# A change to a kernel

A Trainium2 kernel in raw Bass. Each change is traced through the code before it is run; then its result is given, and at the end why.

## The inputs

From the reference program:

~~~python
kernel_name = 'mk_vit_tower_d2_tok_img768_r4_b35e6d'
~~~

The reference program's inputs, by name, type and shape:

~~~text
x: float32 [16, 96, 96, 3]
L0_tok_W_proj: float32 [768, 192]
L0_tok_b_proj: float32 [192]
L0_tok_cls_token: float32 [1, 1, 192]
L0_tok_pos_embedding: float32 [37, 192]
L0_attn_ln1_g: float32 [192]
L0_attn_ln1_b: float32 [192]
L0_attn_Wq: float32 [192, 192]
L0_attn_bq: float32 [192]
L0_attn_Wk: float32 [192, 16]
L0_attn_bk: float32 [16]
L0_attn_Wv: float32 [192, 16]
L0_attn_bv: float32 [16]
L0_attn_ln2_g: float32 [192]
L0_attn_ln2_b: float32 [192]
L0_attn_Wg: float32 [192, 8]
L0_attn_bg: float32 [8]
L0_attn_W1: float32 [8, 192, 768]
L0_attn_b1: float32 [8, 768]
L0_attn_W2: float32 [8, 768, 192]
L0_attn_b2: float32 [8, 192]
L0_ffn_w1: float32 [192, 96]
L0_ffn_b1: float32 [96]
L0_ffn_w2: float32 [96, 8]
L0_ffn_b2: float32 [8]
L0_ffn_down_w: float32 [8, 192, 256]
L0_ffn_down_b: float32 [8, 256]
L0_ffn_up_w: float32 [8, 256, 192]
L0_ffn_gamma: float32 [192]
L0_ffn_beta: float32 [192]
L1_attn_w_qkv: float32 [192, 576]
L1_attn_w_proj: float32 [192, 192]
L1_attn_b_proj: float32 [192]
L1_attn_temperature: float32 [12, 1, 1]
L1_ffn_slots: float32 [64, 192]
L1_ffn_scale: float32 [64]
L1_ffn_fc1_weight: float32 [64, 192, 768]
L1_ffn_fc1_bias: float32 [64, 768]
L1_ffn_fc2_weight: float32 [64, 768, 192]
L1_ffn_fc2_bias: float32 [64, 192]
L1_ffn_norm_weight: float32 [192]
~~~

## The kernel

This version passes the check below. Parts that the changes do not touch are left out, as marked.

~~~python
from contextlib import ExitStack
import numpy as np
import concourse.bass as bass
from concourse import mybir
F32 = mybir.dt.float32
ALU = mybir.AluOpType
ACT = mybir.ActivationFunctionType
X = mybir.AxisListType.X
B, IMG, PATCH, CH = 16, 96, 16, 3
D = 192
KH = D // 2
S = (IMG // PATCH) ** 2 + 1
NTOK = B * S
IPT = 3
TR = IPT * S
TT = -(-B // IPT)
NPAD = TR * TT
LAST = NTOK - (TT - 1) * TR
NH = NTOK // 2
HEADS, HD = 12, 16
HH = HEADS // 2
HW = HH * S
NE = 8
FF = 768
FT = FF // 128
DZ = 256
ZT = DZ // 128
SLOTS = 64
GS = 8
NG = SLOTS // GS
QP = GS // 2
WP = IMG // PATCH
ROW = PATCH * CH
PDIM = PATCH * ROW
KT = PDIM // KH
LN_EPS = 1e-5
CONSTS = {}
# ... lines 38 to 42 left out
NCONST = _at
def constant_table():
    c = np.zeros((128, NCONST), np.float32)
    def put(name, a):
        lo, hi = CONSTS[name]
        c[: a.shape[0], lo:hi] = a
# ... lines 49 to 65 left out
def bcast(ap, axis, n):
    ap = ap.unsqueeze(axis)
    shape = list(ap.shape)
    shape[axis] = n
    return ap.broadcast_to(shape)
def vit_tower(nc, w, consts, out):
    with ExitStack() as ctx:
        def sb(name, shape):
            return ctx.enter_context(nc.sbuf_tensor(name, shape, F32))
        sems = {}
        def sem(name):
            if name not in sems:
                sems[name] = ctx.enter_context(nc.semaphore(name))
            return sems[name]
        ps = ctx.enter_context(nc.psum_tensor("ps", [128, 8, 512], F32))
# ... lines 81 to 85 left out
        at = [0, 0]
        def carve(which, parts, n):
            lo = at[which]
            at[which] = lo + n
            assert at[which] <= QP * 3 * FF
            return (wa, wb)[which][0:parts, lo:lo + n]
# ... lines 92 to 96 left out
        xin = carve(1, B * WP, PATCH * IMG * CH).rearrange("p (r v c) -> p r v c", r=PATCH, v=WP)
        patT = carve(1, KH, KT * B * 36).rearrange("p (k n) -> p k n", k=KT)
        at[1] = 0
        vrep = carve(1, TR, B * D).rearrange("p (b d) -> p b d", b=B)
        kblk = carve(1, KH, 2 * 2 * 2 * HW).rearrange("p (u c i n) -> p u c i n", u=2, c=2, i=2)
        vblk = carve(1, TR, 2 * 2 * 4 * 48).rearrange("p (u i g n) -> p u i g n", u=2, i=2, g=4)
        qT = carve(1, KH, 2 * NPAD).rearrange("p (c n) -> p c n", c=2)
        kT = carve(1, KH, 2 * NPAD).rearrange("p (c n) -> p c n", c=2)
        at[1] = 0
        hT = carve(1, 128, FT * NPAD).rearrange("p (m n) -> p m n", m=FT)
        ohT = carve(1, 128, NPAD)
        zT = hT[:, 0:ZT, :]
        rT = hT[0:KH, ZT, :]
        cst = sb("cst", [128, NCONST])
        def const(name, parts=128):
            lo, hi = CONSTS[name]
            return cst[0:parts, lo:hi]
# ... lines 114 to 119 left out
        slots = sb("slots", [SLOTS, D])
        slsc = sb("slsc", [SLOTS, 1])
        lnv = sb("lnv", [KH, 4, 2])
        nw = sb("nw", [TR, D])
        st = sb("st", [TR, TT, 6])
        mv = sb("mv", [TR, TT, 2])
        rs = sb("rs", [TR, 8])
        ve = sb("ve", [TR, 8])
        m6 = sb("m6", [TR, 4, TT])
        sst = sb("sst", [SLOTS, 12])
        fb1 = sb("fb1", [128, 2, FF])
        fb2 = sb("fb2", [128, 2, D])
        shared = sb("shared", [128, 8540])
        used = [0]
        def share(parts, *dims):
            n = int(np.prod(dims))
            lo = used[0]
            used[0] += n
            assert used[0] <= 8540, used[0]
            v = shared[0:parts, lo:lo + n]
            names = "abcd"[:len(dims)]
            if len(dims) > 1:
                v = v.rearrange(f"p ({' '.join(names)}) -> p {' '.join(names)}", **dict(zip(names, dims)))
            return v
# ... lines 144 to 160 left out
        gamma = share(TR, D)
        beta = share(TR, D)
        wqkv1 = share(KH, 2, 3 * D)
        wpr1 = share(KH, 2, D)
        bpr1 = share(TR, D)
        temp = share(128, HEADS)
        dmask = share(128, HEADS, S)
        rtmp = share(TR, TT, D)
        used[0] -= TT * D
        sc = share(128, 2, HEADS * S)
        pT = share(TR, 2, 512)
        ob = share(128, 2, D)
        mx = share(128, 2, HEADS)
        den = share(128, 2, HEADS)
        lg = share(TR, TT, NE)
        key = share(TR, TT, NE)
# ... lines 177 to 179 left out
        used[0] = 0
# ... lines 181 to 184 left out
        hid = share(128, FF)
# ... lines 186 to 191 left out
        disp = cmT[0:SLOTS, :]
        def load(eng, dst, src, name):
            eng.dma_start(dst, src).then_inc(sem(name), 16)
        def rowb(v, n):
            return v.unsqueeze(0).broadcast_to([n, v.shape[0]])
# ... lines 197 to 207 left out
        def moe_load(sp, u, e):
            load(sp, w1r[:, u], w1d[e], f"ld_w1_{u}")
            load(sp, b1r[:, u], b1d[e], f"ld_w1_{u}")
            load(sp, w2r[:, u], w2d[e], f"ld_w2_{u}")
        def ffn_load(sp, u, e):
            load(sp, downr[:, u], downd[e], f"ld_down_{u}")
            load(sp, downb[:, u], downbd[e], f"ld_down_{u}")
            load(sp, upr[:, u], upd[e], f"ld_up_{u}")
        def fc1_load(sp, u, q, g):
            load(sp, fc1[:, u, q * 3 * FF:(q + 1) * 3 * FF], fc1d[g, q], f"ld_fc1_{u}_{q}")
        def fc2_load(sp, u, q, g):
            for s in (2 * q, 2 * q + 1):
                load(sp, fc2[:, u, s * FT * D:(s + 1) * FT * D], fc2d[g, s], f"ld_fc2_{u}_{q}")
        def bias_load(sp, u, g):
            load(sp, fb1[0:GS, u], fb1d[g], f"ld_fb_{u}")
            load(sp, fb2[0:GS, u], fb2d[g], f"ld_fb_{u}")
        def replicate_v(sp):
            sp.wait_ge(sem("v_ready"), TT)
            for r in range(IPT):
                n = TT if r == 0 else TT - 1
                for g in range(IPT):
                    sp.dma_start(vrep[S * g:S * g + S, r:r + IPT * (n - 1) + 1:IPT, :],
                                 a[S * r:S * r + S, 0:n, :]).then_inc(sem("vrep"), 16)
        def gather_heads(sp):
            for j in range(B // 2):
                sp.wait_ge(sem("o_ready"), j + 1)
                for i in range(2):
                    b = 2 * j + i
                    sp.dma_start(t[S * (b % IPT):S * (b % IPT) + S, b // IPT, :],
                                 ob[64 * i:64 * i + S, j % 2, :]).then_inc(sem(f"gather{j % 2}"), 16)
        def rows_of(k):
            buf = (a, t)[k // 2 % 2][0:KH].rearrange("p x y -> p (x y)")
            return buf[:, (k % 2) * 576:(k % 2) * 576 + 576].rearrange("p (v r c) -> p v r c", v=WP, r=2)
        def emb_out(m, n):
            return xT[:, m, 0:NTOK].rearrange("p (b s) -> p b s", s=S)[:, :, 1:S]\
                .rearrange("p b (y x) -> p b y x", y=WP)[:, :, :, 3 * n:3 * n + 3]
        def emb_in(m, n):
            return ps[0:KH, 4 + 2 * m + n, 0:288].rearrange("p (x b y) -> p b y x", x=3, b=B)
        def hid_out(k, par):
            return hidT[:, 3 * k:3 * k + 3, par, :].rearrange("p m (q two b) -> p m q two b", q=QP, two=2)[:, :, :, par, :]
        def hid_in(k, par):
            return ps[:, 3 + k, 0:384].rearrange("p (m q two b) -> p m q two b", m=3, q=QP, two=2)[:, :, :, par, :]
        NORM = {n: i for i, n in enumerate(("in0", "ln1", "ln2", "ffn", "u", "ln3", "tok0", "tok"))}
        ROOT = {n: i for i, n in enumerate(("slots", "in0", "ln1", "ln2", "ffn", "u", "ln3", "tok0", "ms_a", "ms_x"))}
        TURN = {n: i for i, n in enumerate(("ln1", "ln2", "ffn", "ln3", "proj", "tok"))}
        PAIRS = B // 2
        block = ctx.enter_context(nc.Block())
        @block.sync
        def _(sp):
# ... lines 257 to 314 left out
                fc1_load(sp, 1, q, 1)
            replicate_v(sp)
            gather_heads(sp)
            sp.wait_ge(sem("o_mm"), PAIRS)
            for q in range(QP):
                fc2_load(sp, 1, q, 1)
            with sp.Fori(0, NG // 2 - 1) as g2:
# ... lines 322 to 336 left out
            sp.wait_ge(sem("stored"), 32)
        def embed(pe, mm, k):
            for v in range(2):
                pe.wait_ge(sem(f"patches_copied{v}"), k + 1)
            for m in range(2):
                for n in range(2):
                    ins = mm(ps[0:KH, 4 + 2 * m + n, 0:288], wproj[:, k, KH * m:KH * m + KH],
                             patT[:, k, 288 * n:288 * n + 288], k == 0, k == KT - 1)
                    if k == KT - 1:
                        ins.then_inc(sem("emb_mm"), 1)
        @block.tensor
        def _(pe):
            idn = ident
            def mm(o, l, r, start=True, stop=True, **k):
                return pe.matmul(o, l, r, start=start, stop=stop, **k)
            def to_features(name, src):
                for j in range(TT // 2):
                    for i in range(2):
                        tt = 2 * j + i
                        pe.wait_ge(sem("rows"), TT * NORM[name] + tt + 1)
                        for c in range(2):
                            ins = pe.transpose(ps[0:KH, j, 256 * c + TR * i:256 * c + TR * i + TR],
                                               src[:, tt, KH * c:KH * c + KH], idn[0:TR, 0:TR])
                    ins.then_inc(sem("tp"), 1)
            def attention():
                def scores(j):
                    pe.wait_ge(sem("kblk"), j + 1)
                    if j >= 2:
                        pe.wait_ge(sem("s_read"), j - 1)
                    for c in range(2):
                        for i in range(2):
                            b = 2 * j + i
                            ins = mm(ps[64 * i:64 * i + 64, j % 2, HW * c:HW * c + HW],
                                     qT[:, c, S * b:S * b + 64], kblk[:, j % 2, c, i, :])
                    ins.then_inc(sem("s_mm"), 1)
                scores(0)
                for j in range(B // 2):
                    if j + 1 < B // 2:
                        scores(j + 1)
                    pe.wait_ge(sem("exp"), j + 1)
                    if j >= 2:
                        pe.wait_ge(sem("pT"), j - 1)
                    for g in range(4):
                        ins = pe.transpose(ps[0:TR, 2 + j % 2, 128 * g:128 * g + 128],
                                           sc[:, j % 2, TR * g:TR * g + TR], idn)
                    ins.then_inc(sem("pT_mm"), 1)
                    pe.wait_ge(sem("pT"), j + 1)
                    pe.wait_ge(sem("vblk"), j + 1)
                    if j >= 2:
                        pe.wait_ge(sem("o_ready"), j - 1)
                    for g in range(4):
                        for i in range(2):
                            ins = mm(ps[64 * i:64 * i + 64, 4 + j % 2, 48 * g:48 * g + 48],
                                     pT[:, j % 2, 128 * g + 64 * i:128 * g + 64 * i + 64],
                                     vblk[:, j % 2, i, g, :])
                    ins.then_inc(sem("o_mm"), 1)
            pe.wait_ge(sem("ld_cst"), 16)
            pe.wait_ge(sem("ld_wproj"), 16)
# ... lines 395 to 422 left out
            to_features("ln1", t)
            pe.wait_ge(sem("cols"), 3 * TURN["ln1"] + 3)
            pe.wait_ge(sem("ld_att0"), 16 * N_ATT0)
            W3 = D + 2 * HD
# ... lines 427 to 432 left out
            to_features("ln2", t)
            pe.wait_ge(sem("cols"), 3 * TURN["ln2"] + 3)
            for tt in range(TT):
                for k in range(2):
# ... lines 437 to 474 left out
            to_features("ffn", a)
            pe.wait_ge(sem("cols"), 3 * TURN["ffn"] + 3)
            for n in range(2):
                for k in range(2):
# ... lines 479 to 507 left out
            to_features("ln3", t)
            pe.wait_ge(sem("cols"), 3 * TURN["ln3"] + 3)
            for tt in range(TT):
                for k in range(2):
# ... lines 512 to 527 left out
            for u in range(2):
                pe.wait_ge(sem(f"gather{u}"), 16 * PAIRS)
            for j in range(TT // 2):
                for i in range(2):
# ... lines 532 to 535 left out
            pe.wait_ge(sem("cols"), 3 * TURN["proj"] + 3)
# ... lines 537 to 542 left out
            to_features("tok", t)
            pe.wait_ge(sem("cols"), 3 * TURN["tok"] + 3)
            pe.wait_ge(sem("slT"), 1)
            for n in range(2):
# ... lines 547 to 574 left out
            with pe.Fori(0, NG // 2) as g2:
                for u in range(2):
# ... lines 577 to 594 left out
                    ins.then_inc(sem("cm_tp"), 1)
                    pe.wait_ge(sem("hid"), g * 2 + 2)
                    pe.wait_ge(sem("cmT"), g * 2 + 2)
                    for m in range(FT):
# ... lines 599 to 618 left out
            def __init__(self, eng, name):
                self.eng, self.sem, self.n = eng, sem(name), 0
            def __call__(self, ins):
                self.n += 1
                ins.then_inc(self.sem, 1)
                self.eng.wait_ge(self.sem, self.n)
        @block.vector
        def _(dve):
            step = Steps(dve, "dve_step")
            def stats(src):
                for tt in range(TT):
                    ins = dve.bn_stats(st[:, tt, :], src[:, tt, :])
                step(ins)
                for tt in range(TT):
                    ins = dve.bn_aggr(mv[:, tt, :], st[:, tt, :])
                return ins
            def normalise(name, src, dst):
                stats(src).then_inc(sem("var"), 1)
                dve.wait_ge(sem("rstd"), ROOT[name] + 1)
                for tt in range(TT):
                    dve.tensor_scalar(dst[:, tt, :], src[:, tt, :], mv[:, tt, 0:1], rs[:, tt:tt + 1],
                                      ALU.subtract, ALU.mult).then_inc(sem("rows"), 1)
                dve.wait_ge(sem("rows"), TT * NORM[name] + TT)
            def mean_square(src):
                step(stats(src))
                step(dve.tensor_tensor(m6[:, 0, :], mv[:, :, 0], mv[:, :, 0], ALU.mult))
                dve.tensor_tensor(m6[:, 1, :], m6[:, 0, :], mv[:, :, 1], ALU.add).then_inc(sem("var"), 1)
            def attention():
                def before(j):
                    dve.wait_ge(sem("s_mm"), j + 1)
                    v = ps[:, j % 2, 0:HEADS * S].rearrange("p (h n) -> p h n", h=HEADS)
                    o = sc[:, j % 2, :].rearrange("p (h n) -> p h n", h=HEADS)
                    if j >= 2:
                        dve.wait_ge(sem("pT_mm"), j - 1)
                    dve.tensor_tensor(o, v, dmask[:], ALU.mult).then_inc(sem("s_read"), 1)
                    dve.wait_ge(sem("s_read"), j + 1)
                    step(dve.tensor_reduce(mx[:, j % 2, :], o, X, ALU.max))
                    dve.tensor_tensor(o, o, bcast(mx[:, j % 2, :], 2, S), ALU.subtract).then_inc(sem("s_sub"), 1)
                def after(j):
                    dve.wait_ge(sem("exp"), j + 1)
                    o = sc[:, j % 2, :].rearrange("p (h n) -> p h n", h=HEADS)
                    step(dve.tensor_reduce(den[:, j % 2, :], o, X, ALU.add))
                    step(dve.reciprocal(den[:, j % 2, :], den[:, j % 2, :]))
                    dve.wait_ge(sem("o_mm"), j + 1)
                    if j >= 2:
                        dve.wait_ge(sem(f"gather{j % 2}"), 32 * (j // 2))
                    dve.tensor_tensor(ob[:, j % 2, :].rearrange("p (h d) -> p h d", h=HEADS),
                                      ps[:, 4 + j % 2, 0:D].rearrange("p (h d) -> p h d", h=HEADS),
                                      bcast(den[:, j % 2, :], 2, HD), ALU.mult).then_inc(sem("o_ready"), 1)
                before(0)
                for j in range(B // 2):
                    if j + 1 < B // 2:
                        before(j + 1)
                    after(j)
                for u in range(2):
                    dve.wait_ge(sem(f"gather{u}"), 16 * PAIRS)
            def first_max(src, mask):
                step(dve.tensor_reduce(m6[:, 0, :], src[:], X, ALU.max))
                step(dve.tensor_tensor(mask[:], src[:], bcast(m6[:, 0, :], 2, NE), ALU.is_equal))
                step(dve.tensor_tensor(key[:], mask[:], bcast(const("rev", TR), 1, TT), ALU.mult))
                step(dve.tensor_reduce(m6[:, 0, :], key[:], X, ALU.max))
                step(dve.tensor_tensor(mask[:], key[:], bcast(m6[:, 0, :], 2, NE), ALU.is_equal))
# ... lines 681 to 705 left out
            step(dve.tensor_tensor(sst[:, 8:9], sst[:, 6:7], sst[:, 6:7], ALU.mult))
            dve.tensor_tensor(sst[:, 9:10], sst[:, 8:9], sst[:, 7:8], ALU.add).then_inc(sem("var"), 1)
            step(dve.tensor_tensor(dmask[:], bcast(const("eye"), 1, HEADS), bcast(temp[:], 2, S), ALU.mult))
            step(dve.tensor_scalar(dmask[:], dmask[:], -1.0, 1.0, ALU.mult, ALU.add))
            dve.wait_ge(sem("rstd"), ROOT["slots"] + 1)
            dve.tensor_scalar(slots[:], slots[:], sst[:, 10:11], slsc[:, 0:1], ALU.mult, ALU.mult)\
                .then_inc(sem("slots_rows"), 1)
            dve.wait_ge(sem("slots_tp"), 1)
            dve.tensor_copy(slT[:], ps[0:KH, 7, 0:2 * SLOTS].rearrange("p (c n) -> p c n", c=2))\
                .then_inc(sem("slT"), 1)
            normalise("in0", h, a)
            normalise("ln1", a, t)
            for j in range(TT // 2):
                dve.wait_ge(sem("qkv0_mm"), j + 1)
                if j == 0:
                    dve.wait_ge(sem("ld_att0"), 16 * N_ATT0)
                dve.tensor_tensor(qkv[:, 2 * j:2 * j + 2, :],
                                  ps[0:TR, 3 + j, 0:448].rearrange("p (i d) -> p i d", i=2),
                                  bcast(bqkv0[:], 1, 2), ALU.add).then_inc(sem("qkv0"), 1)
            dve.wait_ge(sem("qkv0"), TT // 2)
            def heads(ap, n):
                return ap.rearrange("p t (h e) -> p t h e", h=n)
            def rope(src, dst, tmp, n):
                def table(name, lo, hi):
                    return bcast(bcast(const(name, TR)[:, lo:hi], 1, n), 1, TT)
                half = HD // 2
                dve.tensor_tensor(heads(dst, n), heads(src, n), table("cos", 0, HD), ALU.mult)
                dve.tensor_tensor(heads(tmp, n)[:, :, :, 0:half], heads(src, n)[:, :, :, half:HD],
                                  table("sin", 0, half), ALU.mult)
                step(dve.tensor_tensor(heads(tmp, n)[:, :, :, half:HD], heads(src, n)[:, :, :, 0:half],
                                       table("sin", half, HD), ALU.mult))
                return dve.tensor_tensor(dst, dst, tmp, ALU.add)
# ... lines 738 to 742 left out
            step(dve.tensor_tensor(s0[:, 1], s0[:, 0], s0[:, 0], ALU.max))
            dve.tensor_tensor(s0[:, 0], s0[:, 0], s0[:, 1], ALU.subtract).then_inc(sem("s0_sub"), 1)
            dve.wait_ge(sem("s0_exp"), 1)
            step(dve.tensor_scalar(s0[:, 1], s0[:, 0], float(HEADS), None, ALU.mult))
# ... lines 747 to 766 left out
            def experts(name, gates):
                with dve.Fori(0, NE // 2) as e2:
                    for u in range(2):
                        e = e2 * 2 + u
                        dve.wait_ge(sem(f"{name}_y"), e * TT + 1)
                        dve.tensor_copy(gcol[:, u, :], gates[:, :, bass.ds(e, 1)].rearrange("p t o -> p (t o)"))\
                            .then_inc(sem(f"{name}_gcol"), 1)
                        dve.wait_ge(sem(f"{name}_gcol"), e + 1)
                        for tt in range(TT):
                            dve.wait_ge(sem(f"{name}_y_mm"), e * TT + (tt + 1))
                            dve.scalar_tensor_tensor(out=a[:, tt, :], in0=ps[0:TR, 4 + tt % 2, 0:D],
                                                     scalar=gcol[:, u, tt:tt + 1], in1=a[:, tt, :],
                                                     op0=ALU.mult, op1=ALU.add).then_inc(sem(f"{name}_y"), 1)
                dve.wait_ge(sem(f"{name}_y"), NE * TT + 1)
            experts("moe", oh)
# ... lines 782 to 786 left out
            step(dve.tensor_reduce(m6[:, 0, :], lg[:], X, ALU.max))
            dve.tensor_tensor(lg[:], lg[:], bcast(m6[:, 0, :], 2, NE), ALU.subtract).then_inc(sem("router_sub"), 1)
            dve.wait_ge(sem("router_exp"), 1)
            step(dve.tensor_reduce(m6[:, 0, :], lg[:], X, ALU.add))
# ... lines 791 to 800 left out
            step(dve.tensor_tensor(oh[:], oh[:], lg[:], ALU.mult))
            step(dve.tensor_reduce(m6[:, 0, :], oh[:], X, ALU.add))
            step(dve.tensor_scalar(m6[:, 0, :], m6[:, 0, :], 1e-8, None, ALU.add))
            step(dve.reciprocal(m6[:, 1, :], m6[:, 0, :]))
            dve.tensor_tensor(gate[:], oh[:], bcast(m6[:, 1, :], 2, NE), ALU.mult).then_inc(sem("ffn_y"), 1)
            experts("ffn", gate)
            normalise("u", a, t)
            step(dve.tensor_tensor(t[:], t[:], bcast(gamma[:], 1, TT), ALU.mult))
            step(dve.tensor_tensor(t[:], t[:], bcast(beta[:], 1, TT), ALU.add))
            step(dve.tensor_tensor(h[:], h[:], t[:], ALU.add))
            normalise("ln3", h, t)
            for j in range(TT // 2):
                dve.wait_ge(sem("v1_mm"), j + 1)
# ... lines 814 to 817 left out
            for j in range(TT // 2):
                dve.wait_ge(sem("proj_mm"), j + 1)
                ins = dve.tensor_tensor(h[:, 2 * j:2 * j + 2, :], h[:, 2 * j:2 * j + 2, :],
                                        ps[0:TR, 5 + j, 0:2 * D].rearrange("p (i d) -> p i d", i=2), ALU.add)
            step(ins)
            normalise("tok0", h, a)
            mean_square(a)
            dve.wait_ge(sem("rstd"), ROOT["ms_a"] + 1)
            for tt in range(TT):
                ins = dve.scalar_tensor_tensor(out=a[:, tt, :], in0=a[:, tt, :], scalar=rs[:, tt:tt + 1], in1=nw[:],
                                               op0=ALU.mult, op1=ALU.mult)
            step(ins)
            mean_square(a)
            dve.wait_ge(sem("rstd"), ROOT["ms_x"] + 1)
            for tt in range(TT):
                dve.tensor_scalar(t[:, tt, :], a[:, tt, :], rs[:, tt:tt + 1], None, ALU.mult)\
                    .then_inc(sem("rows"), 1)
            dve.wait_ge(sem("disp_mm"), 1)
            dve.wait_ge(sem("soft_zero"), 1)
            def by_image(ap):
                return ap.rearrange("p (b s) -> p b s", s=S)
            for n in range(2):
                ins = dve.tensor_reduce(mxd[:, 0, 8 * n:8 * n + 8], by_image(ps[0:SLOTS, 4 + n, 0:NH]), X, ALU.max)
# ... lines 841 to 847 left out
            step(dve.tensor_reduce(mxc[:, 0, :], cps, X, ALU.max))
            dve.tensor_tensor(comb[:], cps, bcast(mxc[:, 0, :], 2, SLOTS), ALU.subtract).then_inc(sem("comb_sub"), 1)
            dve.wait_ge(sem("disp_exp"), 1)
            dd = by_image(disp[:, 0:NTOK])
# ... lines 852 to 859 left out
            dve.tensor_tensor(dmt[:], bcast(ps[0:TR, 6, 0:TT * SLOTS].rearrange("p (t s) -> p t s", t=TT), 2, IPT),
                              bcast(bcast(const("vmask", TR), 1, TT), 3, SLOTS), ALU.mult).then_inc(sem("dm"), 1)
            for c in range(3):
                dve.wait_ge(sem("y_mm"), c + 1)
# ... lines 864 to 879 left out
        def _(act):
            def columns(name, affine=None):
                for j in range(TT // 2):
                    act.wait_ge(sem("tp"), 3 * TURN[name] + j + 1)
                    lo, hi = 2 * TR * j, 2 * TR * j + 2 * TR
                    if affine is None:
                        act.activation(xT[:, :, lo:hi], ps[0:KH, j, :].rearrange("p (c n) -> p c n", c=2)[:, :, 0:2 * TR],
                                       ACT.Copy).then_inc(sem("cols"), 1)
                        continue
                    for c in range(2):
                        ins = act.activation(xT[:, c, lo:hi], ps[0:KH, j, 256 * c:256 * c + 2 * TR], ACT.Identity,
                                             scale=lnv[:, affine, c:c + 1], bias=lnv[:, affine + 1, c:c + 1])
                    ins.then_inc(sem("cols"), 1)
            def attention():
                def values(j):
                    if j >= 2:
                        act.wait_ge(sem("o_mm"), j - 1)
                    for x in range(IPT):
                        for i in range(2):
                            b = 2 * j + i
                            ins = act.activation(
                                vblk[:, j % 2, i, :, HD * x:HD * x + HD],
                                vrep[:, b, :].rearrange("p (g n) -> p g n", g=4)[:, :, HD * x:HD * x + HD],
                                ACT.Identity, scale=const("vmask", TR)[:, x:x + 1])
                    ins.then_inc(sem("vblk"), 1)
                def exps(j):
                    act.wait_ge(sem("s_sub"), j + 1)
                    act.activation(sc[:, j % 2, :], sc[:, j % 2, :], ACT.Exp, scale=HD ** -0.5)\
                        .then_inc(sem("exp"), 1)
                act.wait_ge(sem("vrep"), 16 * 9)
                values(0)
                exps(0)
                for j in range(B // 2):
                    if j + 1 < B // 2:
                        values(j + 1)
                        exps(j + 1)
                    act.wait_ge(sem("pT_mm"), j + 1)
                    if j >= 2:
                        act.wait_ge(sem("o_mm"), j - 1)
                    act.activation(pT[:, j % 2, :], ps[0:TR, 2 + j % 2, :], ACT.Copy).then_inc(sem("pT"), 1)
            for k in range(1, KT, 2):
                act.wait_ge(sem(f"ld_x{k // 2}"), 16)
                if k >= 4:
# ... lines 923 to 931 left out
            for n in range(2):
                act.activation(emb_out(1, n), emb_in(1, n), ACT.Copy).then_inc(sem("emb_cols"), 1)
            act.wait_ge(sem("ld_small"), 16 * N_SMALL)
            columns("ln1", 0)
            act.wait_ge(sem("s0_sub"), 1)
            act.activation(s0[:, 0], s0[:, 0], ACT.Exp, scale=HD ** -0.5).then_inc(sem("s0_exp"), 1)
            columns("ln2", 2)
            act.wait_ge(sem("h_pads"), 1)
# ... lines 940 to 952 left out
            act.wait_ge(sem("router_sub"), 1)
            act.activation(lg[:], lg[:], ACT.Exp).then_inc(sem("router_exp"), 1)
            with act.Fori(0, NE // 2) as e2:
                for u in range(2):
# ... lines 957 to 963 left out
            for q in range(8):
                act.wait_ge(sem("qk1_mm"), q + 1)
                dst = (qT, kT)[q // 4]
                act.activation(dst[:, q // 2 % 2, NH * (q % 2):NH * (q % 2) + NH], ps[0:KH, q % 4, 0:NH], ACT.Copy)\
                    .then_inc(sem("qk1"), 1)
            attention()
            columns("proj")
            columns("tok")
            act.wait_ge(sem("disp_sub"), 1)
            act.activation(disp[:, 0:NTOK], disp[:, 0:NTOK], ACT.Exp).then_inc(sem("disp_exp"), 1)
            act.wait_ge(sem("comb_sub"), 1)
            act.activation(comb[:], comb[:], ACT.Exp).then_inc(sem("comb_exp"), 1)
            for c in range(3):
                act.wait_ge(sem("y_mm"), c + 1)
                act.activation(ycmp[64:128, c], ps[64:128, c, :].rearrange("p (b j) -> p j b", b=B), ACT.Copy)\
                    .then_inc(sem("y_copied"), 1)
            with act.Fori(0, NG) as g:
                act.wait_ge(sem("fc1_used"), g + 2)
                for n in range(2):
                    act.activation(hid[:, 384 * n:384 * n + 384], ps[:, n, 0:384], ACT.Gelu).then_inc(sem("hid"), 1)
                act.wait_ge(sem("cm_tp"), g + 2)
                act.activation(cmT[:, 3 * TR:NPAD], ps[:, 4, 0:3 * TR], ACT.Copy).then_inc(sem("cmT"), 1)
                act.wait_ge(sem("hidT_tp"), g * 2 + 2)
                for par in range(2):
                    act.activation(hid_out(1, par), hid_in(1, par), ACT.Copy).then_inc(sem("hidT"), 1)
        @block.gpsimd
        def _(pool):
            step = Steps(pool, "pool_step")
            def root(out_, in_, eps, name, rows=TR, n=TT, floor=False):
                pool.wait_ge(sem("var"), ROOT[name] + 1)
                half = const("mhalf", rows)[:, 0:n]
                step(pool.tensor_scalar(ve[0:rows, 0:n], in_, *eps))
                ins = pool.tensor_tensor(out_, ve[0:rows, 0:n], half, ALU.pow)
                if floor:
                    step(ins)
                    ins = pool.tensor_scalar(out_, out_, 1e5, None, ALU.min)
                ins.then_inc(sem("rstd"), 1)
            def keys():
                for j in range(B // 2):
                    if j >= 2:
                        pool.wait_ge(sem("s_mm"), j - 1)
                    for i in range(2):
                        b = 2 * j + i
                        for c in range(2):
                            ins = pool.tensor_tensor(kblk[:, j % 2, c, i, :].rearrange("p (x n) -> p x n", x=HH),
                                                     bcast(kT[:, c, S * b:S * b + S], 1, HH),
                                                     bcast(const("kmask", KH), 2, S), ALU.mult)
                    ins.then_inc(sem("kblk"), 1)
# ... lines 1012 to 1014 left out
            pool.memset(fb1[:], 0.0)
            pool.memset(fb2[:], 0.0).then_inc(sem("pads_zero"), 1)
            pool.wait_ge(sem("ld_cst"), 16)
            root(sst[:, 10:11], sst[:, 9:10], (float(D), None, ALU.mult), "slots", SLOTS, 1, True)
            for name in ("in0", "ln1"):
                root(rs[:, 0:TT], mv[:, :, 1], plus, name)
            pool.wait_ge(sem("emb_cols"), 4)
            pool.memset(ohT[:], 0.0)
            pool.memset(hT[:, :, NTOK:NPAD], 0.0).then_inc(sem("h_pads"), 1)
            for name in ("ln2", "ffn", "u", "ln3"):
                root(rs[:, 0:TT], mv[:, :, 1], plus, name)
            pool.memset(qT[:, :, NTOK:NPAD], 0.0).then_inc(sem("q_pads"), 1)
            pool.wait_ge(sem("qk1"), 8)
            keys()
            root(rs[:, 0:TT], mv[:, :, 1], plus, "tok0")
            pool.memset(cmT[:], 0.0)
            pool.memset(hidT[:], 0.0).then_inc(sem("soft_zero"), 1)
            root(rs[:, 0:TT], m6[:, 1, :], plus, "ms_a")
            root(rs[:, 0:TT], m6[:, 1, :], (float(D), None, ALU.mult), "ms_x", floor=True)
            pool.wait_ge(sem("comb"), 1)
            pool.wait_ge(sem("y_copied"), 6)
            with pool.Fori(0, NG // 2) as g2:
                for u in range(2):
                    g = g2 * 2 + u
                    pool.wait_ge(sem("fc1_used"), g2 * 2 + 1)
                    for c in range(3):
                        ins = pool.tensor_tensor(
# ... lines 1042 to 1044 left out
                    ins.then_inc(sem("yg"), 1)
                    pool.wait_ge(sem("cm_tp"), g + 1)
                    for tt in range(TT):
                        ins = pool.tensor_tensor(xe[:, tt],
# ... lines 1049 to 1051 left out
INPUTS = ["x", "L0_tok_W_proj", "L0_tok_b_proj", "L0_tok_cls_token", "L0_tok_pos_embedding", "L0_attn_ln1_g",
# ... lines 1053 to 1058 left out
def kernel(**inputs):
# ... lines 1060 to 1063 left out
    for name in INPUTS:
        v = np.ascontiguousarray(inputs[name])
        arrays[f"in_{name}"] = v
        w[name] = nc.dram_tensor(f"in_{name}", v.shape, mybir.dt.from_np(v.dtype), kind="ExternalInput").ap()
    table = constant_table()
    arrays["consts"] = table
    consts = nc.dram_tensor("consts", table.shape, F32, kind="ExternalInput").ap()
    out = nc.dram_tensor("out", (B, S, D), F32, kind="ExternalOutput").ap()
# ... lines 1072 to 1075 left out
~~~

## The check

Each version is built for the chip and then run in the instruction-level simulator with its race detector on. The run must end, and the outputs must be finite and agree with the reference within bounds. A version can fail by a data race, a semaphore race, a deadlock, NaN or inf, wrong values, a read of memory that it has not written, or a refusal by the build. The simulator fills memory that was never written with NaN and refuses most reads of bytes that still belong to an earlier tile. The race detector takes semaphore waits and drains, with what follows from them, as order. Queue order serves between TensorE's matmuls and transposes, except in the row-tile case below; on another engine it does not order a compute instruction's write after an earlier compute instruction's read, whatever the distance. It also counts as data races, when nothing orders them, two engines on one PSUM bank and 32-partition quadrant, reads included; two matmuls from different row tiles of one tiling mode into one bank and quadrant; and two Pool instructions in which different Q7 cores both read or both write the same 16 partitions, the cores being counted from each operand's start partition. A wait on an engine's compute instruction covers its earlier compute instructions. Most reads of SBUF or PSUM bytes last written under another tensor's name are refused, padding included.

## Change 1, to the kernel above

~~~diff
--- before.py
+++ after.py
@@ -99,9 +99,10 @@
         at[1] = 0
         vrep = carve(1, TR, B * D).rearrange("p (b d) -> p b d", b=B)
         kblk = carve(1, KH, 2 * 2 * 2 * HW).rearrange("p (u c i n) -> p u c i n", u=2, c=2, i=2)
-        vblk = carve(1, TR, 2 * 2 * 4 * 48).rearrange("p (u i g n) -> p u i g n", u=2, i=2, g=4)
+        vblk = carve(1, TR, 2 * 2 * 4 * 51).rearrange("p (u n c) -> p u n c", u=2, c=51)
         qT = carve(1, KH, 2 * NPAD).rearrange("p (c n) -> p c n", c=2)
         kT = carve(1, KH, 2 * NPAD).rearrange("p (c n) -> p c n", c=2)
+        ob = carve(1, 128, 2 * D).rearrange("p (u d) -> p u d", u=2)
         at[1] = 0
         hT = carve(1, 128, FT * NPAD).rearrange("p (m n) -> p m n", m=FT)
         ohT = carve(1, 128, NPAD)
@@ -125,17 +126,19 @@
         mv = sb("mv", [TR, TT, 2])
         rs = sb("rs", [TR, 8])
         ve = sb("ve", [TR, 8])
+        rs2 = sb("rs2", [TR, 8])
+        rs3 = sb("rs3", [TR, 8])
         m6 = sb("m6", [TR, 4, TT])
         sst = sb("sst", [SLOTS, 12])
         fb1 = sb("fb1", [128, 2, FF])
         fb2 = sb("fb2", [128, 2, D])
-        shared = sb("shared", [128, 8540])
+        shared = sb("shared", [128, 8500])
         used = [0]
         def share(parts, *dims):
             n = int(np.prod(dims))
             lo = used[0]
             used[0] += n
-            assert used[0] <= 8540, used[0]
+            assert used[0] <= 8500, used[0]
             v = shared[0:parts, lo:lo + n]
             names = "abcd"[:len(dims)]
             if len(dims) > 1:
@@ -167,9 +170,8 @@
         dmask = share(128, HEADS, S)
         rtmp = share(TR, TT, D)
         used[0] -= TT * D
-        sc = share(128, 2, HEADS * S)
+        sc = share(128, 3, HEADS * S)
         pT = share(TR, 2, 512)
-        ob = share(128, 2, D)
         mx = share(128, 2, HEADS)
         den = share(128, 2, HEADS)
         lg = share(TR, TT, NE)
@@ -247,8 +249,9 @@
             return hidT[:, 3 * k:3 * k + 3, par, :].rearrange("p m (q two b) -> p m q two b", q=QP, two=2)[:, :, :, par, :]
         def hid_in(k, par):
             return ps[:, 3 + k, 0:384].rearrange("p (m q two b) -> p m q two b", m=3, q=QP, two=2)[:, :, :, par, :]
-        NORM = {n: i for i, n in enumerate(("in0", "ln1", "ln2", "ffn", "u", "ln3", "tok0", "tok"))}
-        ROOT = {n: i for i, n in enumerate(("slots", "in0", "ln1", "ln2", "ffn", "u", "ln3", "tok0", "ms_a", "ms_x"))}
+        NORM = {n: i for i, n in enumerate(("in0", "ln1", "ln2", "ffn", "ln3", "tok"))}
+        ROOT = {n: i for i, n in enumerate(("slots", "in0", "ln1", "ln2", "ffn", "u", "ln3", "tok0", "tok"))}
+        VARIANCE = {n: i for i, n in enumerate(("slots", "in0", "ln2", "ffn", "u", "ln3", "tok0"))}
         TURN = {n: i for i, n in enumerate(("ln1", "ln2", "ffn", "ln3", "proj", "tok"))}
         PAIRS = B // 2
         block = ctx.enter_context(nc.Block())
@@ -315,7 +318,8 @@
                 fc1_load(sp, 1, q, 1)
             replicate_v(sp)
             gather_heads(sp)
-            sp.wait_ge(sem("o_mm"), PAIRS)
+            for u in range(2):
+                sp.wait_ge(sem(f"gather{u}"), 16 * PAIRS)
             for q in range(QP):
                 fc2_load(sp, 1, q, 1)
             with sp.Fori(0, NG // 2 - 1) as g2:
@@ -361,24 +365,25 @@
             def attention():
                 def scores(j):
                     pe.wait_ge(sem("kblk"), j + 1)
-                    if j >= 2:
-                        pe.wait_ge(sem("s_read"), j - 1)
+                    if j >= 3:
+                        pe.wait_ge(sem("s_read"), j - 2)
                     for c in range(2):
                         for i in range(2):
                             b = 2 * j + i
-                            ins = mm(ps[64 * i:64 * i + 64, j % 2, HW * c:HW * c + HW],
+                            ins = mm(ps[64 * i:64 * i + 64, j % 3, HW * c:HW * c + HW],
                                      qT[:, c, S * b:S * b + 64], kblk[:, j % 2, c, i, :])
                     ins.then_inc(sem("s_mm"), 1)
                 scores(0)
-                for j in range(B // 2):
-                    if j + 1 < B // 2:
-                        scores(j + 1)
+                scores(1)
+                for j in range(PAIRS):
+                    if j + 2 < PAIRS:
+                        scores(j + 2)
                     pe.wait_ge(sem("exp"), j + 1)
                     if j >= 2:
                         pe.wait_ge(sem("pT"), j - 1)
                     for g in range(4):
-                        ins = pe.transpose(ps[0:TR, 2 + j % 2, 128 * g:128 * g + 128],
-                                           sc[:, j % 2, TR * g:TR * g + TR], idn)
+                        ins = pe.transpose(ps[0:TR, 3 + j % 2, 128 * g:128 * g + 128],
+                                           sc[:, j % 3, TR * g:TR * g + TR], idn)
                     ins.then_inc(sem("pT_mm"), 1)
                     pe.wait_ge(sem("pT"), j + 1)
                     pe.wait_ge(sem("vblk"), j + 1)
@@ -386,9 +391,10 @@
                         pe.wait_ge(sem("o_ready"), j - 1)
                     for g in range(4):
                         for i in range(2):
-                            ins = mm(ps[64 * i:64 * i + 64, 4 + j % 2, 48 * g:48 * g + 48],
-                                     pT[:, j % 2, 128 * g + 64 * i:128 * g + 64 * i + 64],
-                                     vblk[:, j % 2, i, g, :])
+                            n = (64, S)[i]
+                            ins = mm(ps[64 * i:64 * i + n, 5 + j % 2, 51 * g:51 * g + 51],
+                                     pT[:, j % 2, 128 * g + 64 * i:128 * g + 64 * i + n],
+                                     vblk[:, j % 2, 4 * i + g, :])
                     ins.then_inc(sem("o_mm"), 1)
             pe.wait_ge(sem("ld_cst"), 16)
             pe.wait_ge(sem("ld_wproj"), 16)
@@ -639,36 +645,30 @@
                     dve.tensor_scalar(dst[:, tt, :], src[:, tt, :], mv[:, tt, 0:1], rs[:, tt:tt + 1],
                                       ALU.subtract, ALU.mult).then_inc(sem("rows"), 1)
                 dve.wait_ge(sem("rows"), TT * NORM[name] + TT)
-            def mean_square(src):
-                step(stats(src))
-                step(dve.tensor_tensor(m6[:, 0, :], mv[:, :, 0], mv[:, :, 0], ALU.mult))
-                dve.tensor_tensor(m6[:, 1, :], m6[:, 0, :], mv[:, :, 1], ALU.add).then_inc(sem("var"), 1)
             def attention():
                 def before(j):
                     dve.wait_ge(sem("s_mm"), j + 1)
-                    v = ps[:, j % 2, 0:HEADS * S].rearrange("p (h n) -> p h n", h=HEADS)
-                    o = sc[:, j % 2, :].rearrange("p (h n) -> p h n", h=HEADS)
-                    if j >= 2:
-                        dve.wait_ge(sem("pT_mm"), j - 1)
+                    v = ps[:, j % 3, 0:HEADS * S].rearrange("p (h n) -> p h n", h=HEADS)
+                    o = sc[:, j % 3, :].rearrange("p (h n) -> p h n", h=HEADS)
+                    if j >= 3:
+                        dve.wait_ge(sem("pT_mm"), j - 2)
                     dve.tensor_tensor(o, v, dmask[:], ALU.mult).then_inc(sem("s_read"), 1)
                     dve.wait_ge(sem("s_read"), j + 1)
                     step(dve.tensor_reduce(mx[:, j % 2, :], o, X, ALU.max))
                     dve.tensor_tensor(o, o, bcast(mx[:, j % 2, :], 2, S), ALU.subtract).then_inc(sem("s_sub"), 1)
                 def after(j):
-                    dve.wait_ge(sem("exp"), j + 1)
-                    o = sc[:, j % 2, :].rearrange("p (h n) -> p h n", h=HEADS)
-                    step(dve.tensor_reduce(den[:, j % 2, :], o, X, ALU.add))
-                    step(dve.reciprocal(den[:, j % 2, :], den[:, j % 2, :]))
                     dve.wait_ge(sem("o_mm"), j + 1)
+                    v = ps[0:101, 5 + j % 2, 0:204].rearrange("p (h d) -> p h d", h=HEADS)
+                    step(dve.reciprocal(den[0:101, j % 2, :], v[:, :, HD:HD + 1].rearrange("p h o -> p (h o)")))
                     if j >= 2:
                         dve.wait_ge(sem(f"gather{j % 2}"), 32 * (j // 2))
-                    dve.tensor_tensor(ob[:, j % 2, :].rearrange("p (h d) -> p h d", h=HEADS),
-                                      ps[:, 4 + j % 2, 0:D].rearrange("p (h d) -> p h d", h=HEADS),
-                                      bcast(den[:, j % 2, :], 2, HD), ALU.mult).then_inc(sem("o_ready"), 1)
+                    dve.tensor_tensor(ob[0:101, j % 2, :].rearrange("p (h d) -> p h d", h=HEADS), v[:, :, 0:HD],
+                                      bcast(den[0:101, j % 2, :], 2, HD), ALU.mult).then_inc(sem("o_ready"), 1)
                 before(0)
-                for j in range(B // 2):
-                    if j + 1 < B // 2:
-                        before(j + 1)
+                before(1)
+                for j in range(PAIRS):
+                    if j + 2 < PAIRS:
+                        before(j + 2)
                     after(j)
                 for u in range(2):
                     dve.wait_ge(sem(f"gather{u}"), 16 * PAIRS)
@@ -714,7 +714,10 @@
             dve.tensor_copy(slT[:], ps[0:KH, 7, 0:2 * SLOTS].rearrange("p (c n) -> p c n", c=2))\
                 .then_inc(sem("slT"), 1)
             normalise("in0", h, a)
-            normalise("ln1", a, t)
+            dve.wait_ge(sem("rstd"), ROOT["ln1"] + 1)
+            for tt in range(TT):
+                dve.tensor_scalar(t[:, tt, :], h[:, tt, :], mv[:, tt, 0:1], rs2[:, tt:tt + 1],
+                                  ALU.subtract, ALU.mult).then_inc(sem("rows"), 1)
             for j in range(TT // 2):
                 dve.wait_ge(sem("qkv0_mm"), j + 1)
                 if j == 0:
@@ -803,11 +806,19 @@
             step(dve.tensor_scalar(m6[:, 0, :], m6[:, 0, :], 1e-8, None, ALU.add))
             step(dve.reciprocal(m6[:, 1, :], m6[:, 0, :]))
             dve.tensor_tensor(gate[:], oh[:], bcast(m6[:, 1, :], 2, NE), ALU.mult).then_inc(sem("ffn_y"), 1)
+            step(dve.tensor_tensor(h[:], h[:], bcast(beta[:], 1, TT), ALU.add))
             experts("ffn", gate)
-            normalise("u", a, t)
-            step(dve.tensor_tensor(t[:], t[:], bcast(gamma[:], 1, TT), ALU.mult))
-            step(dve.tensor_tensor(t[:], t[:], bcast(beta[:], 1, TT), ALU.add))
-            step(dve.tensor_tensor(h[:], h[:], t[:], ALU.add))
+            stats(a).then_inc(sem("var"), 1)
+            dve.wait_ge(sem("var"), VARIANCE["u"] + 1)
+            for tt in range(TT):
+                ins = dve.scalar_tensor_tensor(out=t[:, tt, :], in0=a[:, tt, :], scalar=mv[:, tt, 0:1], in1=gamma[:],
+                                               op0=ALU.subtract, op1=ALU.mult)
+            step(ins)
+            dve.wait_ge(sem("rstd"), ROOT["u"] + 1)
+            for tt in range(TT):
+                ins = dve.scalar_tensor_tensor(out=h[:, tt, :], in0=t[:, tt, :], scalar=rs[:, tt:tt + 1], in1=h[:, tt, :],
+                                               op0=ALU.mult, op1=ALU.add)
+            step(ins)
             normalise("ln3", h, t)
             for j in range(TT // 2):
                 dve.wait_ge(sem("v1_mm"), j + 1)
@@ -820,18 +831,21 @@
                 ins = dve.tensor_tensor(h[:, 2 * j:2 * j + 2, :], h[:, 2 * j:2 * j + 2, :],
                                         ps[0:TR, 5 + j, 0:2 * D].rearrange("p (i d) -> p i d", i=2), ALU.add)
             step(ins)
-            normalise("tok0", h, a)
-            mean_square(a)
-            dve.wait_ge(sem("rstd"), ROOT["ms_a"] + 1)
-            for tt in range(TT):
-                ins = dve.scalar_tensor_tensor(out=a[:, tt, :], in0=a[:, tt, :], scalar=rs[:, tt:tt + 1], in1=nw[:],
-                                               op0=ALU.mult, op1=ALU.mult)
+            stats(h).then_inc(sem("var"), 1)
+            dve.wait_ge(sem("var"), VARIANCE["tok0"] + 1)
+            for tt in range(TT):
+                dve.scalar_tensor_tensor(out=a[:, tt, :], in0=h[:, tt, :], scalar=mv[:, tt, 0:1], in1=nw[:],
+                                         op0=ALU.subtract, op1=ALU.mult).then_inc(sem("centred"), 1)
+            dve.wait_ge(sem("centred"), TT)
+            dve.wait_ge(sem("rstd"), ROOT["tok"] + 1)
+            for tt in range(TT):
+                dve.tensor_scalar(t[:, tt, :], a[:, tt, :], rs3[:, tt:tt + 1], None, ALU.mult)\
+                    .then_inc(sem("rows"), 1)
+            dve.wait_ge(sem("rows"), TT * NORM["tok"] + TT)
+            dve.wait_ge(sem("squares"), TT)
+            for tt in range(TT):
+                ins = dve.tensor_scalar(a[:, tt, :], a[:, tt, :], rs2[:, tt:tt + 1], None, ALU.mult)
             step(ins)
-            mean_square(a)
-            dve.wait_ge(sem("rstd"), ROOT["ms_x"] + 1)
-            for tt in range(TT):
-                dve.tensor_scalar(t[:, tt, :], a[:, tt, :], rs[:, tt:tt + 1], None, ALU.mult)\
-                    .then_inc(sem("rows"), 1)
             dve.wait_ge(sem("disp_mm"), 1)
             dve.wait_ge(sem("soft_zero"), 1)
             def by_image(ap):
@@ -895,28 +909,28 @@
                     if j >= 2:
                         act.wait_ge(sem("o_mm"), j - 1)
                     for x in range(IPT):
-                        for i in range(2):
-                            b = 2 * j + i
-                            ins = act.activation(
-                                vblk[:, j % 2, i, :, HD * x:HD * x + HD],
-                                vrep[:, b, :].rearrange("p (g n) -> p g n", g=4)[:, :, HD * x:HD * x + HD],
-                                ACT.Identity, scale=const("vmask", TR)[:, x:x + 1])
+                        ins = act.activation(
+                            vblk[:, j % 2, :, 17 * x:17 * x + HD],
+                            vrep[:, 2 * j:2 * j + 2, :].rearrange("p i (g n) -> p (i g) n", g=4)[:, :, HD * x:HD * x + HD],
+                            ACT.Identity, scale=const("vmask", TR)[:, x:x + 1])
                     ins.then_inc(sem("vblk"), 1)
                 def exps(j):
                     act.wait_ge(sem("s_sub"), j + 1)
-                    act.activation(sc[:, j % 2, :], sc[:, j % 2, :], ACT.Exp, scale=HD ** -0.5)\
-                        .then_inc(sem("exp"), 1)
+                    act.activation(sc[:, j % 3, :], sc[:, j % 3, :], ACT.Exp, scale=HD ** -0.5).then_inc(sem("exp"), 1)
+                act.wait_ge(sem("v_ones"), 1)
                 act.wait_ge(sem("vrep"), 16 * 9)
                 values(0)
                 exps(0)
-                for j in range(B // 2):
-                    if j + 1 < B // 2:
+                exps(1)
+                for j in range(PAIRS):
+                    if j + 1 < PAIRS:
                         values(j + 1)
-                        exps(j + 1)
+                    if j + 2 < PAIRS:
+                        exps(j + 2)
                     act.wait_ge(sem("pT_mm"), j + 1)
                     if j >= 2:
                         act.wait_ge(sem("o_mm"), j - 1)
-                    act.activation(pT[:, j % 2, :], ps[0:TR, 2 + j % 2, :], ACT.Copy).then_inc(sem("pT"), 1)
+                    act.activation(pT[:, j % 2, :], ps[0:TR, 3 + j % 2, :], ACT.Copy).then_inc(sem("pT"), 1)
             for k in range(1, KT, 2):
                 act.wait_ge(sem(f"ld_x{k // 2}"), 16)
                 if k >= 4:
@@ -968,6 +982,10 @@
                     .then_inc(sem("qk1"), 1)
             attention()
             columns("proj")
+            for tt in range(TT):
+                act.wait_ge(sem("centred"), tt + 1)
+                act.activation(t[:, tt, :], a[:, tt, :], ACT.Square, accum_out=m6[:, 2, tt:tt + 1])\
+                    .then_inc(sem("squares"), 1)
             columns("tok")
             act.wait_ge(sem("disp_sub"), 1)
             act.activation(disp[:, 0:NTOK], disp[:, 0:NTOK], ACT.Exp).then_inc(sem("disp_exp"), 1)
@@ -990,7 +1008,7 @@
         def _(pool):
             step = Steps(pool, "pool_step")
             def root(out_, in_, eps, name, rows=TR, n=TT, floor=False):
-                pool.wait_ge(sem("var"), ROOT[name] + 1)
+                pool.wait_ge(sem("var"), VARIANCE[name] + 1)
                 half = const("mhalf", rows)[:, 0:n]
                 step(pool.tensor_scalar(ve[0:rows, 0:n], in_, *eps))
                 ins = pool.tensor_tensor(out_, ve[0:rows, 0:n], half, ALU.pow)
@@ -1016,21 +1034,36 @@
             pool.memset(fb2[:], 0.0).then_inc(sem("pads_zero"), 1)
             pool.wait_ge(sem("ld_cst"), 16)
             root(sst[:, 10:11], sst[:, 9:10], (float(D), None, ALU.mult), "slots", SLOTS, 1, True)
-            for name in ("in0", "ln1"):
-                root(rs[:, 0:TT], mv[:, :, 1], plus, name)
+            root(rs[:, 0:TT], mv[:, :, 1], plus, "in0")
+            def second_root(name):
+                step(pool.tensor_tensor(ve[:, 0:TT], rs[:, 0:TT], rs[:, 0:TT], ALU.mult))
+                step(pool.tensor_tensor(ve[:, 0:TT], ve[:, 0:TT], mv[:, :, 1], ALU.mult))
+                step(pool.tensor_scalar(ve[:, 0:TT], ve[:, 0:TT], *plus))
+                step(pool.tensor_tensor(ve[:, 0:TT], ve[:, 0:TT], const("mhalf", TR)[:, 0:TT], ALU.pow))
+                return pool.tensor_tensor(rs2[:, 0:TT], rs[:, 0:TT], ve[:, 0:TT], ALU.mult)
+            pool.wait_ge(sem("rstd"), ROOT["in0"] + 1)
+            second_root("ln1").then_inc(sem("rstd"), 1)
             pool.wait_ge(sem("emb_cols"), 4)
             pool.memset(ohT[:], 0.0)
             pool.memset(hT[:, :, NTOK:NPAD], 0.0).then_inc(sem("h_pads"), 1)
             for name in ("ln2", "ffn", "u", "ln3"):
                 root(rs[:, 0:TT], mv[:, :, 1], plus, name)
             pool.memset(qT[:, :, NTOK:NPAD], 0.0).then_inc(sem("q_pads"), 1)
+            pool.tensor_copy(vblk[:].rearrange("p u n (x c) -> p (u n) x c", x=IPT)[:, :, :, HD],
+                             bcast(const("vmask", TR), 1, 16)).then_inc(sem("v_ones"), 1)
             pool.wait_ge(sem("qk1"), 8)
             keys()
             root(rs[:, 0:TT], mv[:, :, 1], plus, "tok0")
+            pool.wait_ge(sem("rstd"), ROOT["tok0"] + 1)
+            step(second_root("tok0"))
+            pool.wait_ge(sem("squares"), TT)
+            step(pool.tensor_tensor(ve[:, 0:TT], rs2[:, 0:TT], rs2[:, 0:TT], ALU.mult))
+            step(pool.tensor_tensor(ve[:, 0:TT], ve[:, 0:TT], m6[:, 2, :], ALU.mult))
+            step(pool.tensor_tensor(ve[:, 0:TT], ve[:, 0:TT], const("mhalf", TR)[:, 0:TT], ALU.pow))
+            step(pool.tensor_scalar(ve[:, 0:TT], ve[:, 0:TT], 1e5, None, ALU.min))
+            pool.tensor_tensor(rs3[:, 0:TT], rs2[:, 0:TT], ve[:, 0:TT], ALU.mult).then_inc(sem("rstd"), 1)
             pool.memset(cmT[:], 0.0)
             pool.memset(hidT[:], 0.0).then_inc(sem("soft_zero"), 1)
-            root(rs[:, 0:TT], m6[:, 1, :], plus, "ms_a")
-            root(rs[:, 0:TT], m6[:, 1, :], (float(D), None, ALU.mult), "ms_x", floor=True)
             pool.wait_ge(sem("comb"), 1)
             pool.wait_ge(sem("y_copied"), 6)
             with pool.Fori(0, NG // 2) as g2:
~~~

### Trace

1. Hunks in order.
- `vblk` becomes [111, 2, 8, 51], and `ob` moves into `wb`.
- `rs2` and `rs3` are new, and the `shared` limit falls from 8540 to 8500.
- `sc` gets three buffers.
- NORM loses u and tok0, ROOT has tok in place of ms_a and ms_x, and VARIANCE is new.
- SP waits for both gathers before `fc2_load(sp, 1, ...)`.
- PE scores use banks 0-2, pT banks 3-4, outputs banks 5-6 with a ones column.
- DVE drops `mean_square`, `after` takes its denominator from PSUM, and ln1, u and tok are fused.
- ACT changes `values` and `exps`, and adds Square with `accum_out`.
- Pool adds `second_root`, `v_ones` and the rs3 chain.

2. Does `wb` hold the views? Sizes are vrep 3072, kblk 1776, vblk 2*2*4*51 = 816, qT 1332, kT 1332 and ob 384. The sum is 8712, under 9216. hT and ohT end at 4662, below vblk at 4848, so neither meets it. patT spans 4608 to 9216 and is older. Pool passes `wait_ge(sem("emb_cols"), 4)` before writing vblk, and DVE is long past the embedding when it writes ob.

3. Does `shared` fit in 8500? From gamma on, the printed attention views lose 384 and gain 444, a net of +60. The first views (lines 144-160) and the tail (177-179) are left out, so the total cannot be formed. Whole SBUF: the buffer loses 40 words and rs2/rs3 add 16, so it shrinks.

4. `fc2_load` into the region of ob: `gather0` and `gather1` reach 16*8 = 128 each only after every ob read. Those gathers need `o_ready` 8, which needs `o_mm` 8, so the reads of vblk, qT and vrep are finished too.

5. Scores by hand. j=0, 1, 2 write banks 0, 1, 2. j=3 writes bank 0 after `s_read` >= 1. j=7 writes bank 1 after `s_read` >= 5, which is j=4, the last user of bank 1. kblk stays at two buffers: keys(j) waits `s_mm` >= j-1, so keys(2) follows scores(0). `sc[:, j%3]` at j=3 waits `pT_mm` >= 1, and PE waited `exp` before that transpose, so ACT's access is finished as well.

6. `mx` keeps two buffers while DVE runs two ahead. Does the reduce of before(2), writing mx[0], race with the subtract of before(0), which reads it? Queue order would not serve on DVE. The wait `s_read` >= 2 and the step on reduce(1) lie between, both on DVE instructions after subtract(0), and such a wait covers earlier instructions. At j=5, the waits of before(4) cover subtract(3). The same argument holds for den through the steps between after(j) and after(j+2).

7. Can the deeper pipeline deadlock? PE issues scores 0, 1, 2, then transposes 0 on `exp` 1. ACT does values0, exps0, exps1, values1, exps2, then pT0. exps2 needs before(2), which needs `s_mm` 3, which needs kblk 3, which needs `s_mm` 1. Next, before(3) follows after(0), which needs `o_mm` 1, from pT 1 and vblk 1, both available. scores(3) is issued after o(0). In a middle trip, j=4, exps(6) needs before(6); that follows after(3), which needs `o_mm` 4, reached before PE's trip 4. PE issues scores(6) at the start of trip 4 and holds `s_read` >= 4 and keys(6), which waits `s_mm` >= 5. All are met. The last trips issue no new scores or exps.

8. Output shapes. i=0 writes rows 0-63 and i=1 rows 64-100, each 51 wide at 51g, so 204 columns in one bank. DVE reads `ps[0:101, ..., 0:204]`, all written. Head 3g+x lies at 17(3g+x), matching h with d=17. Column 16 is vmask[:, x], so it sums exactly that head's exponentials, at least 1 after the max subtraction. Reciprocal and multiply each take one PSUM input. Gathers read ob rows 0-36 and 64-100, all written. Every start clears written-bits, but no group accumulates over several matmuls.

9. Who writes vblk before the read? `tensor_copy` fills column 16 of all 16 blocks and raises `v_ones`. ACT waits on it, writes columns 0-15 per x in all 8 blocks of a buffer, and raises `vblk`; PE waits on that. `(i g)` merges because 192 = 4*48, and index 4*i+g agrees.

10. PSUM reuse. Banks 0-3 held qk1; keys wait `qk1` 8, so ACT had read them. Transposes into 3 and 4 follow `exp`, hence earlier DVE reads. Outputs in 5 and 6 follow vrep, hence `v_ready`. The v1 banks are in left-out lines, though DVE's reads there precede both paths. For proj in bank 5, PE first waits both gathers. Two engines therefore never meet on a bank in the printed loop.

11. Counts. `var` rises for slots, in0, ln2, ffn, u, ln3, tok0: 7, matching VARIANCE. `rstd` rises for slots, in0, second_root ln1, ln2, ffn, u, ln3, tok0 and the rs3 product: 9, matching ROOT["tok"]+1. `rows` rises six times for in0, ln1, ln2, ffn, ln3, tok: 36, matching NORM. The ln2 and ffn calls on DVE are in left-out lines.

12. Fused ln1. With r = rsqrt(v+eps), a has mean 0 and variance r²v, so rs2 = r·rsqrt(r²v+eps) is right. Pool waits its own `rstd` 2 before reading rs. root("ln2") rewrites ve after `var` 3, which DVE raises after waiting `rstd` 3, so the last read of ve is ordered. The `rows` wait of ln1 went, but the `qkv0` wait covers those reads before mv is rewritten.

13. Fused u. beta is added to h before the experts and (a-m)·gamma·rs after, which is the same sum. mv is covered by `var` >= 5, rs by `rstd` >= 6, with steps between. The load wait of beta is in left-out lines; this read now comes before the ffn loop. The neighbouring temp is read by DVE much earlier, and nothing printed shows beta unready.

14. Fused tok. a becomes c = (h-m)·nw, and ACT sums c² into m6[:, 2, tt]. rs3 = rs2·min((rs2²·sum)^-0.5, 1e5), which equals the former chain. ACT's scratch write to t follows columns("proj"), hence PE's transposes of t. DVE writes t only after `rstd` 9, which follows `squares` 6. Its rescale of a follows `rows` 36 and `squares` 6.

15. Does PE read a before the late rescale? Formerly a was final before `rows` of tok. The token features come from t. The matmul over a is in left-out lines; `dm` is raised after `step(ins)` on the rescale, and a consumer of dmt must follow it. No printed reader is early. The zeroing of cmT and hidT also comes after the rs3 chain, later than before.

16. Forecast: no printed line gives a fault. The riskiest new access is the rewrite of `mx[:, j % 2]` two trips ahead, closed by `dve.wait_ge(sem("s_read"), j + 1)` of the trip between. Remaining doubt rests on the 8500 limit and the left-out waits for beta and a. The version is expected to pass.

Verdict before the run: it passes the check (chance of passing: 79 in 100).

### Result

The version passed the check.

## Why change 1 passed

A near version failed with a data race:

~~~text
RaceCondition: Single-core race (core 0)
READ(shared) without proper synchronization with prior op WRITE(shared) which is Pool instruction #65, but this READ is only synchronized with Pool instructions through #63.
Prior Instruction I-2725 :  PL Memset out=[dt.float32@shared_set+4608:[[8500, 128], [1, 1536]]] mode=Const constant=0  update:S[soft_zero]++1
Current Instruction I-1245 :  PE Matmult wait:S[cols]>=15 out=[dt.float32@ps_set+2560:[[4096, 111], [1, 192]]] in=[dt.float32@shared_set+4713:[[8500, 96], [1, 192]], dt.float32@xT_set:[[1332, 96], [1, 111]]] start_tensor_calc=True stop_tensor_calc=False tile_size=(128, 128) tile_position=(0, 0) 
~~~

From that version to this one:

~~~diff
--- before.py
+++ after.py
@@ -983,8 +983,7 @@
             attention()
             columns("proj")
-            act.wait_ge(sem("soft_zero"), 1)
             for tt in range(TT):
                 act.wait_ge(sem("centred"), tt + 1)
-                act.activation(hid[0:TR, 0:D], a[:, tt, :], ACT.Square, accum_out=m6[:, 2, tt:tt + 1])\
+                act.activation(t[:, tt, :], a[:, tt, :], ACT.Square, accum_out=m6[:, 2, tt:tt + 1])\
                     .then_inc(sem("squares"), 1)
             columns("tok")
@@ -1055,8 +1054,4 @@
             pool.wait_ge(sem("qk1"), 8)
             keys()
-            for u in range(2):
-                pool.wait_ge(sem(f"gather{u}"), 16 * PAIRS)
-            pool.memset(cmT[:], 0.0)
-            pool.memset(hidT[:], 0.0).then_inc(sem("soft_zero"), 1)
             root(rs[:, 0:TT], mv[:, :, 1], plus, "tok0")
             pool.wait_ge(sem("rstd"), ROOT["tok0"] + 1)
@@ -1068,4 +1063,6 @@
             step(pool.tensor_scalar(ve[:, 0:TT], ve[:, 0:TT], 1e5, None, ALU.min))
             pool.tensor_tensor(rs3[:, 0:TT], rs2[:, 0:TT], ve[:, 0:TT], ALU.mult).then_inc(sem("rstd"), 1)
+            pool.memset(cmT[:], 0.0)
+            pool.memset(hidT[:], 0.0).then_inc(sem("soft_zero"), 1)
             pool.wait_ge(sem("comb"), 1)
             pool.wait_ge(sem("y_copied"), 6)
~~~

The easiest thing to break is the timing of `pool.memset(cmT[:], 0.0)` and `pool.memset(hidT[:], 0.0)`. The message's memset raises `soft_zero`, so it is the one of `hidT`, whose columns of `shared` still hold projection weights, by its shape `wpr1`; whether `cmT` meets them too is not shown. The near version zeroed them after `keys()` and the two `gather` waits. Gathered heads are the input of the projection, so they do not show that its matmuls have run.

The message names the pair. Memset I-2725 writes columns 4608 to 6143, and Matmult I-1245 reads 4713 to 4904. The Matmult waits `cols` >= 15, which is 3*4+3 for "proj", and writes bank 5.

Here the memsets follow `root(..., "tok0")`, whose `pool.wait_ge(sem("var"), VARIANCE[name] + 1)` needs 7. DVE raises that seventh `var` with `stats(h)`, after all three `proj_mm` waits and `step(ins)`. The old kernel had the same cover, through `var` >= 8.

Moving the memsets past the rs3 chain also forces out ACT's wait on `soft_zero`. Pool now waits `squares` before raising `soft_zero`, so an ACT wait on `soft_zero` before Square would close a cycle (not run). Scratch also moves from `hid` to `t`, which is idle between the projection transposes and DVE's write after `rstd` 9.

The deciding rule comes from the message and the stated check: a write and a read on two engines need a semaphore path.

On a chip. No chip run of this version is shown, and a pass in the simulator leaves that open.

The trace in hindsight. The forecast was right, but the trace only brushed the real risk. Step 15 notes that the zeroing "also comes after the rs3 chain" and never asks who still reads those `shared` columns. Step 14 closes the scratch write to `t`, and steps 5 to 7 close the deeper pipeline.

Step 4 is false in "reach 16*8 = 128 each only after every ob read". `gather0` reaches 128 with the even pairs, which needs `o_ready` 7; only `gather1` needs 8. The two waits together still cover all reads.

Steps 3, 10, 11, 13, 14 and 15 leaned partly on left-out lines. The pass settles, for the simulator, the 8500 limit, the early read of `beta`, and the late rescale of `a`.

To carry over. When zeroing of a shared buffer is moved, find the last reader of those columns under their older view and check that a wait before the memset covers that reader, not merely its inputs.
